# A change to a kernel

A Trainium2 kernel in raw Bass. Each change is traced through the code before it is run; then its result is given, and at the end why.

## The kernel

This version passes the check below. Parts that the changes do not touch are left out, as marked.

~~~python
import itertools
from contextlib import ExitStack
import concourse.bass as bass
from concourse import mybir
F32 = mybir.dt.float32
BF16 = mybir.dt.bfloat16
I32 = mybir.dt.int32
U32 = mybir.dt.uint32
F32R = mybir.dt.float32r
ALU = mybir.AluOpType
ACT = mybir.ActivationFunctionType
AX = mybir.AxisListType.X
P = 128
BANK = 512
class Queue:
    def __init__(self, engine, step):
        self.run, self.step, self.steps, self.passed = engine, step, 0, {}
    def wait_ge(self, sem, value):
        if value > self.passed.get(id(sem), 0):
            self.run.wait_ge(sem, value)
            self.passed[id(sem)] = value
    def settle(self, ins):
        ins.then_inc(self.step, 1)
        self.steps += 1
        self.wait_ge(self.step, self.steps)
class Banks:
    def __init__(self, filled, emptied):
        self.filled, self.emptied = filled, emptied
        self.count, self.place = [0] * len(filled), {}
    def plan(self, key, bank):
        self.place[key] = (bank, self.count[bank])
        self.count[bank] += 1
    def at(self, *key):
        bank, n = self.place[key]
        return bank, self.filled[bank], self.emptied[bank], n
# ... lines 36 to 48 left out
def build_program(nc, io, shapes):
    B, S, D = shapes["x"]
    T = B * S
    KT = D // P
    NH = shapes["bi"][0]
    DH = D // NH
    NE, NG = shapes["gate_weight"][0], shapes["dominant"][0]
    FI = shapes["down_t"][1]
    CH, L = shapes["ssm"]
    HR = S // CH
    ER = shapes["gate_w"][1]
    FF = shapes["shared_w2"][0]
    CAP = max(1, int(1.0 * T / ER))
    TOKT = T // P
    ST = S // P
    BLK = 4
    NB = BLK * P
    EPS_LN, EPS_X = 1e-5, 1e-6
# ... lines 67 to 69 left out
    JH = GH * FI // P
    NV = NH * VW
    QUADS = NH // 4
    ROW = D + 8
    SPAD = -(-CAP // 8) * 8
    main = ExitStack()
    with main:
        named = {}
        def signal(name):
            if name not in named:
                named[name] = main.enter_context(nc.semaphore(name))
            return named[name]
# ... lines 82 to 85 left out
        sp = Queue(nc.sync, signal("sp_step"))
        psum = main.enter_context(nc.psum_tensor("psum", [P, 8 * BANK], F32))
        bank_t = [psum[:, i * BANK:(i + 1) * BANK] for i in range(8)]
        banks = Banks([signal(f"bank{i}_filled") for i in range(8)], [signal(f"bank{i}_emptied") for i in range(8)])
        x2_d = nc.dram_tensor("x2_scratch", [T, D], F32)
        q3_d = nc.dram_tensor("xn3_t_scratch", [D, T], F32)
        xn2_d = nc.dram_tensor("xn2_scratch", [T, D], F32)
        x3_d = nc.dram_tensor("x3_scratch", [T, D], F32)
        slots_d = nc.dram_tensor("slots_scratch", [ER * SPAD, D + 8], F32)
        kpad_d = nc.dram_tensor("ssm_padded_scratch", [CH, P - 1 + L + 1], F32)
        def sbuf(ctx, name, shape, dt=F32):
            return ctx.enter_context(nc.sbuf_tensor(name, shape, dt))
        ident = sbuf(main, "ident", [P, P])
        ident_b = sbuf(main, "ident_b", [P, P], BF16)
        minus_half = sbuf(main, "minus_half", [P, 2 * NH])
        bn = sbuf(main, "bn", [P, BLK, 6])
        mv = sbuf(main, "mv", [P, BLK, 2])
        rstd = sbuf(main, "rstd", [P, BLK])
# ... lines 104 to 108 left out
        pool.run.affine_select(out=ident[:, :], in_=ident[:, :], compare_op=ALU.not_equal,
                               fill=1.0, base=0, pattern=[[-1, P]], channel_multiplier=1).then_inc(ident_made, 1)
# ... lines 111 to 126 left out
        def product(out, lhs, rhs, first, last):
            pe.run.matmul(out, lhs[0], rhs[0], start=first, stop=False)
            pe.run.matmul(out, lhs[0], rhs[1], start=False, stop=False)
            return pe.run.matmul(out, lhs[1], rhs[0], start=False, stop=last)
        both = ExitStack()
        with both:
# ... lines 133 to 135 left out
            w_gate = [sb(f"w_gate_{c}", [P, KT, GH * FI], F32R) for c in "hl"]
            w_up = [sb(f"w_up_{c}", [P, KT, GH * FI], F32R) for c in "hl"]
            w_down = [sb(f"w_down_{c}", [P, JH, D], F32R) for c in "hl"]
            of_group = sb("of_group", [3 * NE, NG, FI], BF16)
            sel = sb("sel", [3 * NE, T], BF16)
            xn_t1 = [sb(f"xn_t_{c}", [P, KT, S], F32R) for c in "hl"]
            xn2 = sb("xn2", [P, ST, D])
            th = [sb(f"th{i}", [P, S]) for i in range(2)]
            a_t = [sb(f"a_t_{c}", [P, JH, S], F32R) for c in "hl"]
# ... lines 145 to 156 left out
            def weight_pieces(half, stages):
                for gl in range(GH):
                    v = stages[gl % len(stages)].rearrange("p (k n) -> p k n", k=KT)
                    cols = slice(gl * FI, (gl + 1) * FI)
# ... lines 161 to 197 left out
            def gate_up_pe(b, half, jl, xt):
                cols = slice(jl * P, (jl + 1) * P)
# ... lines 200 to 252 left out
            with one:
# ... lines 254 to 306 left out
                x_moved = [signal(f"x{i}_loaded_then_stored") for i in range(3)]
# ... lines 308 to 423 left out
                def tensor_attention():
                    pe.wait_ge(patterns_made, 4)
                    pe.wait_ge(group_ready, 1)
                    for name, b, *at in order:
# ... lines 428 to 482 left out
                        elif name == "weighted":
# ... lines 484 to 489 left out
                            terms = [(0, 0), (0, 1), (1, 0), (1, 1), (0, 2), (2, 0)]
# ... lines 491 to 884 left out
                def sync_attention():
# ... lines 886 to 913 left out
                    for name, b, *at in order:
# ... lines 915 to 922 left out
                        elif name == "store_x2":
# ... lines 924 to 926 left out
                            sp.run.dma_start(x2v[b], x_t[b % 3][:, :, :]).then_inc(x_moved[b % 3], 16)
                    sp.wait_ge(xn2_stored, 16 * B)
                    for i in range(3):
                        sp.wait_ge(x_moved[i], 32 * len(range(i, B, 3)))
# ... lines 931 to 935 left out
            nc.all_engine_barrier()
            two = ExitStack()
            with two:
# ... lines 939 to 1006 left out
                def scalar_second():
                    for piece, parts_of in weight_pieces(1, stages):
                        act.wait_ge(stage2_loaded[piece % 4], loaded_by(piece, 4))
                        for src, parts in parts_of:
                            act.run.copy(parts[0], src).then_inc(weight_high, 1)
                    for name, b, *at in order2:
                        if name == "turn":
                            for i in range(ST):
                                bank, filled, emptied, n = banks.at(name, b, i)
                                act.wait_ge(filled, n + 1)
                                if b >= 2:
                                    _, gate_filled, _, gate_n = banks.at("gate_up", b - 2, 1, JH - 1)
# ... lines 1019 to 1032 left out
                def vector_second():
                    for piece, parts_of in weight_pieces(1, stages):
                        dve.wait_ge(stage2_loaded[piece % 4], loaded_by(piece, 4))
                        for m, (src, parts) in enumerate(parts_of):
                            dve.wait_ge(weight_high, SPLITS + splits_before(piece) + m + 1)
                            dve.run.tensor_tensor(parts[1], src, parts[0].bitcast(F32), ALU.subtract).then_inc(weight_low, 1)
                    for name, b, *at in order2:
                        if name == "turn":
                            for i in range(ST):
# ... lines 1042 to 1044 left out
                                dve.run.tensor_tensor(xn_t2[b % 2][1][:, :, i * P:(i + 1) * P],
                                                      bank_t[bank].rearrange("p (k n) -> p k n", k=KT),
                                                      xn_t2[b % 2][0][:, :, i * P:(i + 1) * P].bitcast(F32),
                                                      ALU.subtract).then_inc(emptied, 1)
# ... lines 1049 to 1072 left out
                def sync_second():
                    for piece, _ in weight_pieces(1, stages):
# ... lines 1075 to 1077 left out
                    def fetch(b):
                        if b >= B:
                            return
                        if b >= 2:
                            for i in range(ST):
                                bank, filled, emptied, n = banks.at("turn", b - 2, i)
# ... lines 1084 to 1101 left out
                                bank, filled, emptied, n = banks.at(name, b, i)
                                sp.wait_ge(emptied, n + 1)
                            sp.run.dma_start(q3_d[:, b * S:(b + 1) * S].rearrange("(k p) n -> p k n", p=P),
                                             xn3_t[b % 2][:, :, :]).then_inc(q3_stored[b % 2], 16)
                    for i in range(3):
                        sp.wait_ge(xp_moved[i], 32 * len(range(i, B, 3)))
                    for i in range(2):
                        sp.wait_ge(q3_stored[i], 16 * len(range(i, B, 2)))
                tensor_second()
                scalar_second()
                vector_second()
                gpsimd_second()
# ... lines 1114 to 1394 stand in the diff
            gpsimd_convolution()
            sync_convolution()
        nc.all_engine_barrier()
        dd = ExitStack()
        with dd:
            def sbd(name, shape, dt=F32, ctx=dd):
                return sbuf(ctx, name, shape, dt)
            FT = FF // P
            HALF = SPAD // 2
            N7 = ER * TOKT
            NBLK = T // NB
            NT = -(-SPAD // P)
            BIG = 1 << 20
            PIECES = KT + FT
            w1_raw = sbd("w1_raw", [P, KT, 2 * FF])
            w2_raw = sbd("w2_raw", [P, FT, D])
            w1s = [[sbd(f"w1_{i}_{c}", [P, KT, 2 * FF], F32R) for c in "hl"] for i in range(2)]
            w2s = [[sbd(f"w2_{i}_{c}", [P, FT, D], F32R) for c in "hl"] for i in range(2)]
            sg = [sbd(f"sg{i}", [P, NB]) for i in range(2)]
            pr = sbd("pr", [P, NB])
            at1 = [sbd(f"at_{c}", [P, FT, NB], F32R) for c in "hl"]
            gw = [sbd(f"gw_{c}", [P, KT, ER], F32R) for c in "hl"]
            w_order = [(io["shared_w1"], io["shared_w2"])] + [(io["routed_w1"][e], io["routed_w2"][e]) for e in range(ER)]
# ... lines 1418 to 1431 left out
            def expert_piece_act(n, i):
# ... lines 1433 to 1438 left out
                act.run.copy(parts[0], src).then_inc(expert_high, 1)
            def expert_piece_dve(n, i):
# ... lines 1441 to 1443 left out
                dve.run.tensor_tensor(parts[1], src, parts[0].bitcast(F32), ALU.subtract).then_inc(expert_low, 1)
            def plan_hidden(call, f, half_):
                banks.plan(("hidden", call, f, half_), 2 * f + half_)
            def hidden_pe(call, n, f, half_, c0, w, xt):
# ... lines 1448 to 1450 left out
                cols = slice(half_ * FF + f * P, half_ * FF + (f + 1) * P)
# ... lines 1452 to 1459 left out
            def hidden_split_act(call, f, c0, w, at_, out_key):
# ... lines 1461 to 1465 left out
                act.run.copy(at_[0][:, f, c0:c0 + w], pr[:, 0:w]).then_inc(hidden_high, 1)
            def hidden_dve(call, f, c0, w, at_):
# ... lines 1468 to 1472 left out
                dve.run.tensor_tensor(pr[:, 0:w], sg[f][:, 0:w], bank_t[bank][:, 0:w], ALU.mult).then_inc(emptied, 1)
                dve.wait_ge(emptied, m + 1)
                dve.wait_ge(hidden_high, call * FT + f + 1)
                dve.run.tensor_tensor(at_[1][:, f, c0:c0 + w], pr[:, 0:w], at_[0][:, f, c0:c0 + w].bitcast(F32),
                                      ALU.subtract).then_inc(hidden_low, 1)
            tok = ExitStack()
            with tok:
# ... lines 1480 to 1500 left out
                base = sbd("base", [P, ER], ctx=tok)
# ... lines 1502 to 1531 left out
                def shared_sections():
                    section = [("tile", 1, j) for j in range(BLK)]
                    for blk in range(NBLK):
                        n = blk * BLK + BLK
                        for s in range(2 * FT + 1):
# ... lines 1537 to 1540 left out
                            turned = s < BLK and n + s < TOKT
# ... lines 1542 to 1627 left out
                def tile_split_act(run, i):
# ... lines 1629 to 1631 left out
                    if run == 0 and blk >= 2:
                        _, f_, _, m = banks.at("logits", blk - 2)
                        act.wait_ge(f_, m + 1)
                    elif run == 1 and blk < 2:
                        _, f_, _, m = banks.at("logits", NBLK - 2 + blk)
                        act.wait_ge(f_, m + 1)
                    elif run == 1:
                        _, f_, _, m = banks.at("hidden", blk - 2, FT - 1, 0)
# ... lines 1640 to 1673 left out
                def vector_shared():
# ... lines 1675 to 1693 left out
                    def count(limit, op, into):
# ... lines 1695 to 1707 left out
                    for name, *at in order3:
# ... lines 1709 to 1778 left out
                        elif name == "out_add":
# ... lines 1780 to 1784 left out
                            dve.run.tensor_tensor(x3i[i % 3][:, :], x3i[i % 3][:, :], bank_t[bank], ALU.add).then_inc(emptied, 1)
# ... lines 1786 to 1804 left out
                def sync_shared():
                    sp.run.dma_start(gw_raw[:, :, :], io["gate_w"].rearrange("(k p) n -> p k n", p=P)).then_inc(gate_loaded, 16)
                    sp.run.dma_start(eb[:, :], io["expert_bias"].rearrange("(a n) -> a n", a=1).broadcast_to([P, ER])
                                     ).then_inc(gate_loaded, 16)
                    for name, *at in order3:
                        if name == "weights" and at[1] == 0:
                            load_expert(at[0])
                        elif name == "out":
# ... lines 1813 to 1815 left out
                            sp.run.dma_start(x3i[i % 3][:, :], x3_d[i * P:(i + 1) * P, :]).then_inc(x3_moved[i % 3], 16)
                        elif name == "out_add":
# ... lines 1818 to 1820 left out
                            sp.run.dma_start(io["out"][i * P:(i + 1) * P, :], x3i[i % 3][:, :]).then_inc(x3_moved[i % 3], 16)
                    for i in range(3):
                        sp.wait_ge(x3_moved[i], 32 * len(range(i, TOKT, 3)))
                    sp.wait_ge(scattered, 16 * 2 * TOKT)
# ... lines 1825 to 1839 left out
            nc.all_engine_barrier()
            ex_ = ExitStack()
            with ex_:
# ... lines 1843 to 1891 left out
                def scalar_experts():
                    for name, e, i in order4:
                        if name == "turn":
# ... lines 1895 to 1897 left out
                            if e >= 2:
                                _, f_, _, m_ = banks.at("hidden", NBLK + 2 * (e - 2) + 1, FT - 1, 0)
                                act.wait_ge(f_, m_ + 1)
                            act.run.copy(xte[e % 2][0][:, :, i * P:i * P + n], turned_view(bank, n)).then_inc(slots_high, 1)
# ... lines 1902 to 1908 left out
                def vector_experts():
                    for name, e, i in order4:
                        if name == "turn":
# ... lines 1912 to 1915 left out
                            dve.run.tensor_tensor(xte[e % 2][1][:, :, i * P:i * P + n], turned_view(bank, n),
                                                  xte[e % 2][0][:, :, i * P:i * P + n].bitcast(F32), ALU.subtract).then_inc(emptied, 1)
# ... lines 1918 to 1922 left out
                        elif name == "routed":
# ... lines 1924 to 1928 left out
                            dve.run.tensor_scalar(yg[i % 3][0:n, :], bank_t[bank][0:n, :], xg[q][0:n, D + 1 + e:D + 2 + e], None,
                                                  ALU.mult).then_inc(emptied, 1)
                def gpsimd_experts():
                    for name, e, i in order4:
                        if name == "routed":
# ... lines 1934 to 1939 left out
                            pool.run.indirect_dma_start(
                                out=io["out"][:, :],
                                out_offset=bass.IndirectOffsetOnAxis(ap=xg[q][0:n, D:D + 1].bitcast(U32), axis=0),
                                in_=yg[i % 3][0:n, :], in_offset=None, bounds_check=T + P - 1, oob_is_err=True,
                                compute_op=ALU.add).then_inc(out_added[i % 3], 16)
# ... lines 1945 to 1962 left out
                scalar_experts()
                vector_experts()
                gpsimd_experts()
                sync_experts()
        nc.all_engine_barrier()
def kernel(**inputs):
    import numpy as np
    import concourse.bacc as bacc
    from concourse.bass_utils import run_bass_kernel_spmd
    a = {k: np.asarray(v) for k, v in inputs.items()}
    B, S, D = a["x"].shape
    T = B * S
# ... lines 1975 to 1984 stand in the diff
        "gate_weight_t": np.ascontiguousarray(a["L0_ffn_gate_weight"].T),
        "gate_up_t": np.ascontiguousarray(a["L0_ffn_gate_up_proj"].transpose(0, 2, 1)),
        "down_t": np.ascontiguousarray(a["L0_ffn_down_proj"].transpose(0, 2, 1)),
        "merge": a["L0_ffn_merge_groups"], "dominant": a["L0_ffn_dominant_experts"],
        "ssm": a["L1_xattn_ssm_kernel"], "skip": a["L1_xattn_D"],
        "gate_w": a["L1_ffn_gate_w"], "expert_bias": a["L1_ffn_expert_bias"],
        "shared_w1": a["L1_ffn_shared_w1"][0], "shared_w2": a["L1_ffn_shared_w2"][0],
        "routed_w1": a["L1_ffn_routed_w1"], "routed_w2": a["L1_ffn_routed_w2"],
    }
    arrays = {k: np.ascontiguousarray(v) for k, v in arrays.items()}
    nc = bacc.Bacc("TRN2", target_bir_lowering=False, num_devices=1)
    io = {k: nc.dram_tensor("in_" + k, list(v.shape), mybir.dt.from_np(v.dtype), kind="ExternalInput").ap()
          for k, v in arrays.items()}
    io["out"] = nc.dram_tensor("out_x", [T + 128, D], F32, kind="ExternalOutput").ap()
    shapes = {k: v.shape for k, v in arrays.items()}
    shapes["x"] = (B, S, D)
    shapes["gate_weight"] = a["L0_ffn_gate_weight"].shape
    build_program(nc, io, shapes)
    r = run_bass_kernel_spmd(nc, [{"in_" + k: v for k, v in arrays.items()}], core_ids=[0])
    return r.results[0]["out_x"][:T].reshape(B, S, D)
~~~

## The check

Each version is built for the chip and then run in the instruction-level simulator with its race detector on. The run must end, and the outputs must be finite and agree with the reference within bounds. A version can fail by a data race, a semaphore race, a deadlock, NaN or inf, wrong values, a read of memory that it has not written, or a refusal by the build. The simulator fills memory that was never written with NaN and refuses most reads of bytes that still belong to an earlier tile. The race detector takes semaphore waits and drains, with what follows from them, as order. Queue order serves between TensorE's matmuls and transposes, except in the row-tile case below; on another engine it does not order a compute instruction's write after an earlier compute instruction's read, whatever the distance. It also counts as data races, when nothing orders them, two engines on one PSUM bank and 32-partition quadrant, reads included; two matmuls from different row tiles of one tiling mode into one bank and quadrant; and two Pool instructions in which different Q7 cores both read or both write the same 16 partitions, the cores being counted from each operand's start partition. A wait on an engine's compute instruction covers its earlier compute instructions. Most reads of SBUF or PSUM bytes last written under another tensor's name are refused, padding included.

## Change 1, to the kernel above

~~~diff
--- before.py
+++ after.py
@@ -1114,281 +1114,300 @@
                 sync_second()
             nc.all_engine_barrier()
         late = main.enter_context(ExitStack())
-        store = sbuf(late, "store", [P, max(KT * T, TOKT * ROW)])
-        rows = store[:, 0:TOKT * ROW].rearrange("p (t c) -> p t c", c=ROW)
+        rows = sbuf(late, "rows", [P, TOKT, ROW])
         HB = B // 2
+        KB = KT * HB
         NP_ = HR * (HR // 2) + HR // 2
-        EARLY = 4
-        units = ([(h, 0) for h in range(EARLY)] + [(h, i) for h in range(EARLY, CH) for i in range(2)]
-                 + [(h, 1) for h in range(EARLY)])
-        uses = [h for n, (h, i) in enumerate(units) if n == 0 or units[n - 1][0] != h]
-        use_of = list(itertools.accumulate(int(n > 0 and units[n - 1][0] != h) for n, (h, i) in enumerate(units)))
-        N = len(units)
-        last_unit = {use_of[n]: n for n in range(N)}
+        UG = CH // 2
+        N = 2 * CH
+        NG_ = N // 2
+        TILES = TOKT // BLK
         cc = ExitStack()
         with cc:
             def sbc(name, shape, dt=F32):
                 return sbuf(cc, name, shape, dt)
-            cr = store[:, 0:KT * T].rearrange("p (k n) -> p k n", k=KT)
-            qo = sbc("qo", [P, KT, T])
-            toep_raw = [sbc(f"toep_raw{i}", [P, L]) for i in range(2)]
-            toep = [[sbc(f"toep{i}_{c}", [P, L], F32R) for c in "hl"] for i in range(2)]
-            kxs = [sbc(f"kx{i}", [P, KT * HB, 12]) for i in range(2)]
-            kv_raw = [sbc(f"kv_raw{i}", [P, KT * HB, NP_]) for i in range(2)]
-            kv = [[sbc(f"kv{i}_{c}", [P, KT * HB, NP_], F32R) for c in "hl"] for i in range(2)]
-            qx = sbc("qx", [P, KT, HB, 16])
-            yf = [sbc(f"yf{i}", [P, KT, HB, HR, HR]) for i in range(2)]
+            q_half = [sbc(f"q_half{i}", [P, KT, HB * S]) for i in range(2)]
+            toep = [sbc(f"toep{i}", [P, L]) for i in range(3)]
+            kx = [sbc(f"kx{i}", [P, 2 * KB, 12]) for i in range(2)]
+            kv = [sbc(f"kv{i}", [P, 2 * KB, NP_]) for i in range(2)]
+            qx = [sbc(f"qx{i}", [P, 2, KB, 16]) for i in range(2)]
+            yx = [sbc(f"yx{i}", [P, KB, 11 * 4]) for i in range(2)]
+            terms = [sbc(f"terms{i}", [P, KB, HR, HR]) for i in range(2)]
             fill = sbc("fill", [P, ROW])
             less_mean = sbc("less_mean", [P, BLK])
-            xl3 = [sbc(f"xl3_{i}", [P, 2, D]) for i in range(3)]
-            xl3 += [y[:, :, :, :, :].rearrange("p k b d j -> p (k b d j)")[:, i * 2 * D:(i + 1) * 2 * D].rearrange(
-                "p (t c) -> p t c", t=2) for y in yf for i in range(KT * HB * HR * HR // (2 * D))]
-            NX = len(xl3)
-            G = TOKT // 2
-            ct = io["ctx_rev"].rearrange("(k p) n -> p k n", p=P)
+            x_own = sbc("x_own", [P, BLK, D])
+            x_late = [a[:, :, :].rearrange("p n c -> p (n c)")[:, 0:BLK * D].rearrange("p (t c) -> p t c", t=BLK)
+                      for a in kv]
+            x_late += [a[:, :, :, :].rearrange("p n j c -> p (n j c)").rearrange("p (t c) -> p t c", t=BLK) for a in terms]
+            HT = TILES // 2
+            xl_of = [x_own[:, :, :]] * HT + x_late
             qd = q3_d[:, :].rearrange("(k p) n -> p k n", p=P)
-            x2p = x2_d[:, :].rearrange("(g t p) d -> g p t d", p=P, t=2)
-            x3p = x3_d[:, :].rearrange("(g t p) d -> g p t d", p=P, t=2)
+            x2p = x2_d[:, :].rearrange("(g t p) d -> g p t d", p=P, t=BLK)
+            x3p = x3_d[:, :].rearrange("(g t p) d -> g p t d", p=P, t=BLK)
             fill_zeroed = signal("fill_zeroed")
             fill_made = signal("fill_made")
             fill_stored = signal("fill_stored")
-            context_loaded = [signal(f"context_loaded{i}") for i in range(2)]
+            kx_loaded = [signal(f"kx_loaded{i}") for i in range(2)]
             query_loaded = [signal(f"query_loaded{i}") for i in range(2)]
-            toep_loaded = [signal(f"toep_loaded{i}") for i in range(2)]
-            toep_high = signal("toep_high")
-            toep_low = signal("toep_low")
-            extended = signal("rows_extended")
+            toep_loaded = [signal(f"toep_loaded{i}") for i in range(3)]
+            squared = signal("pairs_squared")
             multiplied = signal("pairs_multiplied")
-            pairs_high = signal("pairs_high")
-            pairs_low = signal("pairs_low")
             convolved = signal("convolved")
-            unfolded = signal("unfolded")
+            copied = signal("convolved_copied")
+            near_done = signal("near_terms_done")
+            crossed = signal("crossed_terms_done")
             windowed = signal("query_windowed")
-            summed = signal("pairs_summed")
-            rows_moved = [signal(f"rows{i}_loaded_then_stored") for i in range(NX)]
+            summed = signal("terms_summed")
+            turned = signal("tokens_turned")
+            tiles_added = signal("tokens_added")
+            own_moved = signal("x_own_loaded_then_stored")
+            late_moved = [signal(f"x_late{i}_loaded_then_stored") for i in range(HT)]
             row_norm_variance = signal("row_norm_variance")
+            row_norm_scale = signal("row_norm_scale")
             row_norm_inverse = signal("row_norm_inverse")
             row_normalised = signal("row_normalised")
             numbered = signal("rows_numbered")
-            for g in range(G):
-                for j in range(2):
-                    banks.plan(("residual", g, j), (2 * g + j) % 4)
-            splits_at = [n for n in range(N) if (n == 0 or use_of[n] != use_of[n - 1]) and use_of[n] + 1 < len(uses)]
+            turns = []
+            for n in range(N):
+                turns.append(("unit", n))
+                if n >= CH and (n - CH) % (CH // HT) == 2:
+                    turns.append(("tiles", (n - CH) // (CH // HT)))
+            turns += [("tiles", HT + r) for r in range(HT)]
+            set_of = {turn: i % 2 for i, turn in enumerate(turns)}
+            before_of = {turn: (turns[i - 2] if i >= 2 else None) for i, turn in enumerate(turns)}
+            def x_moved(r):
+                return (own_moved, 32 * r) if r < HT else (late_moved[r - HT], 0)
+            def set_4d(turn):
+                s = set_of[turn]
+                return psum[:, s * KT * BANK:(s + 1) * KT * BANK].rearrange("p (n c) -> p n c", c=64)
+            def window(tile, offset, steps):
+                return bass.AP(tile.tensor, tile.offset + offset, [list(tile.ap[0])] + steps)
             def tensor_convolution():
-                for n in range(N):
-                    u = use_of[n]
-                    w = toep[u % 2]
-                    pe.wait_ge(toep_low, u + 1)
-                    pe.wait_ge(pairs_low, n + 1)
-                    pe.wait_ge(unfolded, n - 1)
-                    for o in range(KT):
-                        t = bank_t[(n % 2) * KT + o]
-                        for k in range(o + 1):
-                            ins = product(t[:, 0:HB * NP_], [p[:, (o - k) * P:(o - k + 1) * P] for p in w],
-                                          [p[:, k * HB:(k + 1) * HB, :].rearrange("p b c -> p (b c)") for p in kv[n % 2]],
-                                          k == 0, k == o)
-                    ins.then_inc(convolved, 1)
-                pe.wait_ge(summed, N)
-                pe.wait_ge(unfolded, N)
-                for g in range(G):
-                    for j in range(2):
-                        bank, filled, emptied, m = banks.at("residual", g, j)
-                        pe.wait_ge(emptied, m)
-                        c = (2 * g + j) * P
-                        for k in range(KT):
-                            ins = pe.run.transpose(bank_t[bank][:, k * P:(k + 1) * P], qo[:, k, c:c + P], ident[:, :])
-                        ins.then_inc(filled, 1)
+                for turn in turns:
+                    kind, n = turn
+                    old = before_of[turn]
+                    if old and old[0] == "unit":
+                        pe.wait_ge(copied, old[1] + 1)
+                    elif old:
+                        pe.wait_ge(tiles_added, old[1] + 1)
+                    if kind == "unit":
+                        g, w = n // 2, toep[n % 3]
+                        pe.wait_ge(toep_loaded[n % 3], 16 * (n // 3 + 1))
+                        pe.wait_ge(squared, g + 1)
+                        pe.wait_ge(multiplied, g + 1)
+                        for o in range(KT):
+                            out = bank_t[set_of[turn] * KT + o].rearrange("p (b c) -> p b c", c=64)[:, :, 0:NP_]
+                            for k in range(o + 1):
+                                pairs = kv[g % 2][:, n % 2 * KB + k * HB:n % 2 * KB + (k + 1) * HB, :]
+                                ins = pe.run.matmul(out, w[:, (o - k) * P:(o - k + 1) * P], pairs, start=(k == 0), stop=(k == o))
+                        ins.then_inc(convolved, 1)
+                    else:
+                        half, r = n // HT, n % HT
+                        pe.wait_ge(summed, CH * (half + 1))
+                        for j in range(BLK):
+                            c = (r * BLK + j) * P
+                            for k in range(KT):
+                                ins = pe.run.transpose(bank_t[set_of[turn] * KT + j][:, k * P:(k + 1) * P],
+                                                       q_half[half][:, k, c:c + P], ident[:, :])
+                        ins.then_inc(turned, 1)
             def scalar_convolution():
-                def toep_split(u):
-                    act.wait_ge(toep_loaded[u % 2], 16 * (u // 2 + 1))
-                    if u >= 2:
-                        act.wait_ge(convolved, last_unit[u - 2] + 1)
-                    act.run.copy(toep[u % 2][0][:, :], toep_raw[u % 2][:, :]).then_inc(toep_high, 1)
-                def extend_rows(n):
-                    h, half = units[n]
-                    c = cr[:, :, half * HB * S:(half + 1) * HB * S].rearrange("p k (b h i) -> p k b h i", b=HB, i=HR)
-                    x = kxs[n % 2][:, :, :].rearrange("p (k b) i -> p k b i", k=KT)
-                    act.wait_ge(context_loaded[half], 16 * KT)
-                    act.wait_ge(multiplied, n - 1)
-                    act.run.copy(x[:, :, :, 0:HR], c[:, :, :, h, :])
-                    act.run.copy(x[:, :, :, HR:12], c[:, :, :, h, 0:4]).then_inc(extended, 1)
-                def split_products(n):
-                    act.wait_ge(multiplied, n + 1)
-                    act.wait_ge(convolved, n - 1)
-                    act.run.copy(kv[n % 2][0][:, :, :], kv_raw[n % 2][:, :, :]).then_inc(pairs_high, 1)
-                def unfold(n):
-                    f = yf[n % 2]
-                    y = psum[:, (n % 2) * KT * BANK:(n % 2 + 1) * KT * BANK].rearrange("p (o c) -> p o c", o=KT)[
-                        :, :, 0:HB * NP_].rearrange("p o (b c) -> p o b c", b=HB)
-                    act.wait_ge(convolved, n + 1)
-                    act.wait_ge(summed, n - 1)
-                    act.run.copy(f[:, :, :, 0:4, :].rearrange("p o b d j -> p o b (d j)"), y[:, :, :, 0:32])
-                    for c in range(2):
-                        act.run.copy(f[:, :, :, 4, 4 * c:4 * c + 4], y[:, :, :, 32:36])
-                    for d in range(5, 8):
-                        c = 8 - d
-                        act.run.copy(f[:, :, :, d, 0:c], y[:, :, :, c * 8 + d:c * 8 + 8])
-                        ins = act.run.copy(f[:, :, :, d, c:8], y[:, :, :, c * 8:c * 8 + 8 - c])
-                    ins.then_inc(unfolded, 1)
-                def normalise(g):
-                    act.wait_ge(row_norm_inverse, g + 1)
-                    act.wait_ge(summed, N)
-                    act.wait_ge(pairs_low, N)
+                def prepare(g):
+                    half, h = g // UG, 2 * (g % UG)
+                    act.wait_ge(kx_loaded[g % 2], 16 * (g // 2 + 1))
+                    act.wait_ge(convolved, 2 * (g - 1))
+                    near = kv[g % 2][:, :, 0:4 * HR].rearrange("p n (i d) -> p n i d", d=4)
+                    act.run.activation(near[:, :, :, 0], kx[g % 2][:, :, 0:HR], ACT.Square).then_inc(squared, 1)
+                    act.wait_ge(query_loaded[half], 16 * KT)
+                    act.wait_ge(crossed, 2 * (g - 1))
+                    act.wait_ge(near_done, 2 * (g - 1))
+                    q = q_half[half][:, :, :].rearrange("p k (b n) -> p (k b) n", b=HB)[:, :, h * HR:(h + 2) * HR].rearrange(
+                        "p n (u i) -> p u n i", u=2)
+                    act.run.copy(qx[g % 2][:, :, :, 0:HR], q)
+                    act.run.copy(qx[g % 2][:, :, :, HR:15], q[:, :, :, 0:HR - 1]).then_inc(windowed, 1)
+                def copy_unit(n):
+                    y = set_4d(("unit", n))
+                    act.wait_ge(near_done, n + 1)
+                    act.wait_ge(crossed, n - 1)
+                    act.run.copy(yx[n % 2][:, :, 12:44], y[:, :, 0:4 * HR])
+                    act.run.copy(yx[n % 2][:, :, 0:12], y[:, :, 20:4 * HR]).then_inc(copied, 1)
+                def normalise(r):
+                    act.wait_ge(row_norm_inverse, r + 1)
                     act.wait_ge(numbered, 1)
-                    for j in range(2):
-                        i = g % 2 * 2 + j
-                        ins = act.run.activation(rows[:, 2 * g + j, 0:D], xl3[g % NX][:, j, :], ACT.Identity,
-                                                 bias=less_mean[:, i:i + 1])
-                    act.settle(ins)
-                    for j in range(2):
-                        i = g % 2 * 2 + j
-                        ins = act.run.activation(rows[:, 2 * g + j, 0:D], rows[:, 2 * g + j, 0:D], ACT.Identity,
-                                                 scale=rstd[:, i:i + 1])
+                    for j in range(BLK):
+                        ins = act.run.activation(rows[:, r * BLK + j, 0:D], xl_of[r][:, j, :], ACT.Identity,
+                                                 bias=less_mean[:, j:j + 1], scale=rstd[:, j:j + 1])
                     ins.then_inc(row_normalised, 1)
-                toep_split(0)
-                extend_rows(0)
-                extend_rows(1)
-                split_products(0)
-                extend_rows(2)
-                for n in range(N + 1):
-                    if n + 1 < N:
-                        split_products(n + 1)
-                    if n > 0:
-                        unfold(n - 1)
-                    if n + 3 < N:
-                        extend_rows(n + 3)
-                    if n in splits_at:
-                        toep_split(use_of[n] + 1)
-                for g in range(G):
-                    normalise(g)
+                prepare(0)
+                for turn in turns:
+                    kind, n = turn
+                    if kind == "unit":
+                        if n % 2 == 0 and n // 2 + 1 < NG_:
+                            prepare(n // 2 + 1)
+                        copy_unit(n)
+                        if n >= CH and (n - CH) % (CH // HT) == 5:
+                            normalise((n - CH) // (CH // HT))
+                    elif n >= HT:
+                        normalise(n)
             def vector_convolution():
                 dve.run.memset(fill[:, :], 0.0).then_inc(fill_zeroed, 1)
-                def toep_split(u):
-                    dve.wait_ge(toep_loaded[u % 2], 16 * (u // 2 + 1))
-                    dve.wait_ge(toep_high, u + 1)
-                    dve.run.tensor_tensor(toep[u % 2][1][:, :], toep_raw[u % 2][:, :], toep[u % 2][0][:, :].bitcast(F32),
-                                          ALU.subtract).then_inc(toep_low, 1)
-                def sum_pairs(n):
-                    h, half = units[n]
-                    f = yf[n % 2]
-                    qv = qo[:, :, half * HB * S:(half + 1) * HB * S].rearrange("p k (b h i) -> p k b h i", b=HB, i=HR)
-                    dve.wait_ge(query_loaded[half], 16 * KT)
-                    dve.run.tensor_copy(qx[:, :, :, 0:8], qv[:, :, :, h, :])
-                    dve.settle(dve.run.tensor_copy(qx[:, :, :, 8:15], qv[:, :, :, h, 0:7]))
-                    dve.wait_ge(unfolded, n + 1)
-                    base = qx[:, :, :, :]
-                    win = bass.AP(base.tensor, base.offset, [list(base.ap[0]), [16, KT * HB], [1, 8], [1, 8]])
-                    fv = f[:, :, :, :, :].rearrange("p o b d j -> p (o b) d j")
-                    dve.settle(dve.run.tensor_tensor(fv, fv, win, ALU.mult))
-                    dve.run.tensor_reduce(qv[:, :, :, h, :], f[:, :, :, :, :].rearrange("p o b d j -> p o b j d"),
-                                          AX, ALU.add).then_inc(summed, 1)
-                    dve.wait_ge(summed, n + 1)
-                def add_residual(g):
-                    x = xl3[g % NX]
-                    for j in range(2):
-                        bank, filled, emptied, m = banks.at("residual", g, j)
-                        dve.wait_ge(filled, m + 1)
-                        dve.wait_ge(rows_moved[g % NX], 32 * (g // NX) + 16)
-                        dve.run.tensor_tensor(x[:, j, :], x[:, j, :], bank_t[bank], ALU.add).then_inc(emptied, 1)
-                    dve.wait_ge(emptied, m + 1)
-                    s = slice(g % 2 * 2, g % 2 * 2 + 2)
-                    dve.wait_ge(row_normalised, g - 1)
-                    for j in range(2):
-                        ins = dve.run.bn_stats(bn[:, g % 2 * 2 + j, :], x[:, j, :])
+                def near_terms(n):
+                    g = n // 2
+                    y = set_4d(("unit", n))
+                    q = qx[g % 2][:, n % 2, :, :]
+                    f = terms[n % 2][:, :, :, :]
+                    dve.wait_ge(convolved, n + 1)
+                    dve.wait_ge(windowed, g + 1)
+                    dve.wait_ge(summed, n - 1)
+                    dve.run.tensor_tensor(f[:, :, :, 0:4], y[:, :, 0:4 * HR].rearrange("p n (i d) -> p n i d", d=4),
+                                          window(q, 0, [[16, KB], [1, HR], [1, 4]]), ALU.mult)
+                    far = y[:, :, 4 * HR:NP_]
+                    dve.run.tensor_tensor(window(f, 4, [[HR * HR, KB], [4 * HR, 2], [HR, 4]]),
+                                          far.unsqueeze(2).broadcast_to([P, KB, 2, 4]),
+                                          window(q, 4, [[16, KB], [4, 2], [1, 4]]), ALU.mult).then_inc(near_done, 1)
+                def sum_terms(n):
+                    half, h = n // CH, n % CH
+                    dve.wait_ge(near_done, n + 1)
+                    dve.wait_ge(crossed, n + 1)
+                    q = q_half[half][:, :, :].rearrange("p k (b n) -> p (k b) n", b=HB)[:, :, h * HR:(h + 1) * HR]
+                    dve.run.tensor_reduce(q, terms[n % 2][:, :, :, :], AX, ALU.add).then_inc(summed, 1)
+                def add_residual(r):
+                    x = xl_of[r]
+                    moved, count = x_moved(r)
+                    dve.wait_ge(turned, r + 1)
+                    dve.wait_ge(moved, count + 16)
+                    for j in range(BLK):
+                        ins = dve.run.tensor_tensor(x[:, j, :], x[:, j, :], bank_t[set_of["tiles", r] * KT + j], ALU.add)
+                    ins.then_inc(tiles_added, 1)
+                def statistics(r):
+                    dve.wait_ge(tiles_added, r + 1)
+                    dve.wait_ge(row_normalised, r)
+                    for j in range(BLK):
+                        ins = dve.run.bn_stats(bn[:, j, :], xl_of[r][:, j, :])
                     dve.settle(ins)
-                    for j in range(2):
-                        ins = dve.run.bn_aggr(mv[:, g % 2 * 2 + j, :], bn[:, g % 2 * 2 + j, :])
+                    for j in range(BLK):
+                        ins = dve.run.bn_aggr(mv[:, j, :], bn[:, j, :])
                     dve.settle(ins)
-                    dve.run.tensor_scalar(less_mean[:, s], mv[:, s, 0], -1.0, None, ALU.mult)
-                    dve.run.tensor_scalar(rstd[:, s], mv[:, s, 1], EPS_LN, None, ALU.add).then_inc(row_norm_variance, 1)
-                toep_split(0)
-                for n in range(N + 1):
-                    if n > 0:
-                        sum_pairs(n - 1)
-                    if n in splits_at:
-                        toep_split(use_of[n] + 1)
-                for g in range(G):
-                    add_residual(g)
+                    dve.run.tensor_scalar(less_mean[:, :], mv[:, :, 0], -1.0, None, ALU.mult)
+                    dve.run.tensor_scalar(rstd[:, :], mv[:, :, 1], EPS_LN, None, ALU.add).then_inc(row_norm_variance, 1)
+                for turn in turns:
+                    kind, n = turn
+                    if kind == "unit":
+                        near_terms(n)
+                        if n > 0:
+                            sum_terms(n - 1)
+                        if n >= CH and (n - CH) % (CH // HT) == 3:
+                            statistics((n - CH) // (CH // HT))
+                        if n == N - 1:
+                            sum_terms(n)
+                    else:
+                        add_residual(n)
+                        if n >= HT:
+                            statistics(n)
             def gpsimd_convolution():
                 pool.wait_ge(fill_zeroed, 1)
                 pool.run.iota(fill[:, D:D + 1].bitcast(I32), pattern=[[0, 1]], base=T, channel_multiplier=1).then_inc(fill_made, 1)
-                def pair_products(n):
-                    kx = kxs[n % 2]
-                    pool.wait_ge(extended, n + 1)
-                    pool.wait_ge(pairs_low, n - 1)
-                    base = kx[:, :, :]
-                    near = bass.AP(base.tensor, base.offset, [list(base.ap[0]), [12, KT * HB], [1, 4], [1, HR]])
-                    out = kv_raw[n % 2][:, :, 0:4 * HR].rearrange("p n (d i) -> p n d i", d=4)
-                    pool.run.tensor_tensor(out, kx[:, :, 0:HR].unsqueeze(2).broadcast_to([P, KT * HB, 4, HR]), near, ALU.mult)
-                    pool.run.tensor_tensor(kv_raw[n % 2][:, :, 4 * HR:], kx[:, :, 0:4], kx[:, :, 4:8], ALU.mult
-                                           ).then_inc(multiplied, 1)
-                def split_products(n):
-                    raw, (hi, lo) = kv_raw[n % 2], kv[n % 2]
-                    pool.wait_ge(pairs_high, n + 1)
-                    pool.wait_ge(multiplied, n + 1)
-                    pool.run.tensor_tensor(lo[:, :, :], raw[:, :, :], hi[:, :, :].bitcast(F32), ALU.subtract).then_inc(pairs_low, 1)
-                for n in range(2):
-                    pair_products(n)
-                split_products(0)
-                for n in range(N):
-                    if n + 2 < N:
-                        pair_products(n + 2)
-                    if n + 1 < N:
-                        split_products(n + 1)
-                pool.wait_ge(extended, N)
+                def pair_products(g):
+                    k, out = kx[g % 2][:, :, :], kv[g % 2][:, :, :]
+                    pool.wait_ge(kx_loaded[g % 2], 16 * (g // 2 + 1))
+                    pool.wait_ge(convolved, 2 * (g - 1))
+                    pool.run.tensor_tensor(window(out, 1, [[NP_, 2 * KB], [4, HR], [1, 3]]),
+                                           k[:, :, 0:HR].unsqueeze(3).broadcast_to([P, 2 * KB, HR, 3]),
+                                           window(k, 1, [[12, 2 * KB], [1, HR], [1, 3]]), ALU.mult)
+                    pool.run.tensor_tensor(out[:, :, 4 * HR:NP_], k[:, :, 0:4], k[:, :, 4:8], ALU.mult).then_inc(multiplied, 1)
+                def crossed_terms(n):
+                    g = n // 2
+                    pool.wait_ge(copied, n + 1)
+                    pool.wait_ge(windowed, g + 1)
+                    pool.wait_ge(summed, n - 1)
+                    pool.run.tensor_tensor(window(terms[n % 2][:, :, :, :], 5, [[HR * HR, KB], [HR, HR], [1, 3]]),
+                                           window(yx[n % 2][:, :, :], 3, [[44, KB], [4, HR], [3, 3]]),
+                                           window(qx[g % 2][:, n % 2, :, :], 5, [[16, KB], [1, HR], [1, 3]]),
+                                           ALU.mult).then_inc(crossed, 1)
+                def inverse(r):
+                    pool.wait_ge(row_norm_variance, r + 1)
+                    pool.run.tensor_tensor(rstd[:, :], rstd[:, :], minus_half[:, 0:BLK], ALU.pow).then_inc(row_norm_scale, 1)
+                    pool.wait_ge(row_norm_scale, r + 1)
+                    pool.run.tensor_tensor(less_mean[:, :], less_mean[:, :], rstd[:, :], ALU.mult).then_inc(row_norm_inverse, 1)
+                pair_products(0)
                 pool.run.iota(rows[:, :, D:D + 1].bitcast(I32), pattern=[[P, TOKT], [0, 1]], base=0,
                               channel_multiplier=1).then_inc(numbered, 1)
-                for g in range(G):
-                    s = slice(g % 2 * 2, g % 2 * 2 + 2)
-                    pool.wait_ge(row_norm_variance, g + 1)
-                    pool.run.tensor_tensor(rstd[:, s], rstd[:, s], minus_half[:, 0:2], ALU.pow).then_inc(row_norm_inverse, 1)
+                for turn in turns:
+                    kind, n = turn
+                    if kind == "unit":
+                        if n % 2 == 0 and n // 2 + 1 < NG_:
+                            pair_products(n // 2 + 1)
+                        crossed_terms(n)
+                        if n >= CH and (n - CH) % (CH // HT) == 4:
+                            inverse((n - CH) // (CH // HT))
+                    elif n >= HT:
+                        inverse(n)
             def sync_convolution():
-                def fetch_toep(u):
-                    if u >= 2:
-                        sp.wait_ge(toep_low, u - 1)
-                    row = kpad_d[uses[u]:uses[u] + 1, :]
-                    sp.run.dma_start(toep_raw[u % 2][:, :], bass.AP(row.tensor, row.offset, [[1, P], [1, L]])
-                                     ).then_inc(toep_loaded[u % 2], 16)
-                fetch_toep(0)
-                for half in range(2):
+                def fetch_pairs(g):
+                    if g >= 2:
+                        sp.wait_ge(squared, g - 1)
+                        sp.wait_ge(multiplied, g - 1)
+                    sp.run.dma_start(kx[g % 2][:, :, :], io["ctx_pairs"][g].rearrange("p (n c) -> p n c", c=12)
+                                     ).then_inc(kx_loaded[g % 2], 16)
+                def fetch_toep(n):
+                    if n >= N:
+                        return
+                    if n >= 3:
+                        sp.wait_ge(convolved, n - 2)
+                    row = kpad_d[n % CH:n % CH + 1, :]
+                    sp.run.dma_start(toep[n % 3][:, :], bass.AP(row.tensor, row.offset, [[1, P], [1, L]])
+                                     ).then_inc(toep_loaded[n % 3], 16)
+                def fetch_queries(half):
                     cols = slice(half * HB * S, (half + 1) * HB * S)
                     for k in range(KT):
-                        sp.run.dma_start(cr[:, k, cols], ct[:, k, cols]).then_inc(context_loaded[half], 16)
-                    for k in range(KT):
-                        sp.run.dma_start(qo[:, k, cols], qd[:, k, cols]).then_inc(query_loaded[half], 16)
-                    if half == 0:
-                        fetch_toep(1)
+                        sp.run.dma_start(q_half[half][:, k, :], qd[:, k, cols]).then_inc(query_loaded[half], 16)
+                def fetch_x2(r):
+                    moved, count = x_moved(r)
+                    if 0 < r < HT:
+                        sp.wait_ge(moved, count)
+                        sp.wait_ge(row_normalised, r)
+                    elif HT <= r < HT + 2:
+                        sp.wait_ge(convolved, N)
+                    elif r >= HT + 2:
+                        sp.wait_ge(summed, N)
+                    sp.run.dma_start(xl_of[r], x2p[r]).then_inc(moved, 16)
+                def store_x3(r):
+                    moved, count = x_moved(r)
+                    sp.wait_ge(tiles_added, r + 1)
+                    sp.run.dma_start(x3p[r], xl_of[r]).then_inc(moved, 16)
+                fetch_pairs(0)
+                fetch_toep(0)
+                fetch_queries(0)
+                fetch_toep(1)
+                fetch_pairs(1)
+                fetch_toep(2)
                 fills = 0
                 for n in range(N):
-                    if n in splits_at and use_of[n] + 2 < len(uses):
-                        fetch_toep(use_of[n] + 2)
-                    if n == 2 * EARLY:
+                    if n == 4:
+                        fetch_queries(1)
+                    if n == 8:
                         sp.wait_ge(fill_made, 1)
                         for s0 in range(0, ER * SPAD, P):
                             m = min(P, ER * SPAD - s0)
                             sp.run.dma_start(slots_d[s0:s0 + m, :], fill[0:m, :]).then_inc(fill_stored, 16)
                             fills += 1
                         sp.run.dma_start(io["out"][T:T + P, :], fill[:, 0:D]).then_inc(fill_stored, 16)
-                def fetch_x2(g):
-                    if g < G:
-                        if 3 <= g < NX:
-                            sp.wait_ge(summed, N)
-                        if g >= NX:
-                            sp.wait_ge(rows_moved[g % NX], 32 * (g // NX))
-                            sp.wait_ge(row_normalised, g - NX + 1)
-                        sp.run.dma_start(xl3[g % NX][:, :, :], x2p[g]).then_inc(rows_moved[g % NX], 16)
-                for g in range(NX):
-                    fetch_x2(g)
-                for g in range(G + 1):
-                    if g < G:
-                        bank, filled, emptied, m = banks.at("residual", g, 1)
-                        sp.wait_ge(emptied, m + 1)
-                        sp.run.dma_start(x3p[g], xl3[g % NX][:, :, :]).then_inc(rows_moved[g % NX], 16)
-                    if g > 0:
-                        fetch_x2(g + NX - 1)
+                    if n % 2 == 0 and n // 2 + 2 < NG_:
+                        fetch_pairs(n // 2 + 2)
+                    fetch_toep(n + 3)
+                    if n >= CH - 1:
+                        m, p = divmod(n - CH, CH // HT)
+                        if p == CH // HT - 1 and m + 1 < HT:
+                            fetch_x2(m + 1)
+                        if p == 4:
+                            store_x3(m)
+                for r in range(HT, TILES):
+                    fetch_x2(r)
+                for r in range(HT, TILES):
+                    store_x3(r)
                 sp.wait_ge(fill_stored, 16 * (fills + 1))
-                for i in range(NX):
-                    sp.wait_ge(rows_moved[i], 32 * len(range(i, G, NX)))
+                sp.wait_ge(own_moved, 32 * HT)
+                for moved in late_moved:
+                    sp.wait_ge(moved, 32)
             tensor_convolution()
             scalar_convolution()
             vector_convolution()
@@ -1975,10 +1994,12 @@
     NH = a["L0_xattn_bi"].shape[0]
     ctx = a["ctx_2048"].reshape(T, D)
     ctx_t = np.ascontiguousarray(ctx.T)
+    CH = a["L1_xattn_ssm_kernel"].shape[0]
+    pairs = ctx_t.reshape(D // 128, 128, 2, B // 2, CH // 2, 2, S // CH)[:, ::-1].transpose(2, 4, 1, 5, 0, 3, 6)
     arrays = {
         "x": a["x"].reshape(T, D),
         "ctx_t": ctx_t,
-        "ctx_rev": np.ascontiguousarray(ctx_t.reshape(D // 128, 128, T)[:, ::-1, :]).reshape(D, T),
+        "ctx_pairs": np.concatenate([pairs, pairs[..., 0:4]], axis=-1).reshape(CH, 128, -1),
         "ctx_v": np.concatenate([ctx.reshape(T, NH, D // NH), np.ones((T, NH, 1), ctx.dtype)], axis=2).reshape(T, -1),
         "w_if": np.concatenate([a["L0_xattn_Wi"], a["L0_xattn_Wf"]], axis=1),
         "bi": a["L0_xattn_bi"], "bf": a["L0_xattn_bf"], "ln_scale": a["L0_xattn_ln_scale"],
~~~

### Trace

1. The hunks in order.
   - `store` becomes the tensor `rows`. `cr`, `qo`, the F32R splits, `yf`, the unfolding and the `residual` bank plans go.
   - New or changed SBUF names are `q_half`, `toep` (3), `kx`, `kv`, `qx`, `yx`, `terms` and `x_own`, plus views `x_late` of `kv` and `terms`.
   - New semaphores include `squared`, `copied`, `near_done`, `crossed`, `turned`, `tiles_added`, `own_moved` and `late_moved`.
   - A `turns` list alternates two PSUM sets of four banks.
   - All five engine programs are rewritten. The host replaces `ctx_rev` with `ctx_pairs`.

2. Shapes. `k=KT` over a 512-column bank with `i * P` slices gives KT=4, D=512. Old slices of 32 and 36 give HR=8, NP_=36. `c=64` gives 8 groups per bank, so HB=8, B=16, KB=32. T is not printed; four `x_late` views and the `r >= HT + 2` branch fit T=4096: CH=32, N=64, NG_=32, TILES=8, HT=4. `kv` has 64·36=2304 words and `terms` 32·64=2048, enough for BLK·D=2048.

3. Does it fit? In bytes: rows 66560, q_half 65536, toep 6144, kx 6144, kv 18432, qx 8192, yx 11264, terms 16384, fill 2080, less_mean 16, x_own 8192, sum 208944. The old sum at the same T is 207920. The usable partition is about 212992 by the Trainium skill's SBUF page. About 4048 remain; printed main tensors (ident 512, ident_b 256, bn 96, mv 32, rstd 16, minus_half 8·NH) take about 1 KiB. Lines 104 to 108 are left out, so the total cannot be closed, but growth is 1024 bytes and nothing printed exceeds the room.

4. Is the host layout right? Axes (k,p,half,b,pair,u,i) transpose to (half,pair,p,u,k,b,i), then 12 wide with the first four repeated. Group g = half·16+pair; inside, n=(u k b), 64 entries. The matmul slices `n % 2 * KB + k * HB`, which agrees. Partitions are reversed as before.

5. Are the products and windows right? `kv[4i+d]` is x[i]x[i+d]: ACT writes d=0, Pool d=1..3 reading up to index 10 of 12, and columns 32..35 hold distance 4. `near_terms` makes terms[j,d]=pair(j,j+d)·q[j+d]. Far terms land at 4+32a+8b with q[4+4a+b]. For d=5+e the needed pair is i=(j+e-3) mod 8 at distance 3-e. In `yx`, shifted by three i's, that address is 4(j+e)+3-e = 3+4j+3e, exactly the window; its maximum is 37 of 44. The `qx` maximum is 14, and entry 15 is never read. The old unfolding gave the same values.

6. Can a buffer be overwritten early?
   - `kx`: fetch g waits `squared` and `multiplied` at g-1, both readers of g-2.
   - `kv`: both writers wait `convolved, 2 * (g - 1)`.
   - `toep`: fetch n waits `convolved, n - 2`, unit n-3.
   - `qx`: waits crossed and near_done at 2(g-1).
   - `yx`: waits crossed n-1. `terms`: both writers wait summed n-1.
   - `q_half`: the reduce follows near_done, which follows windowed.
   
   ACT and Pool fill `kv` at once, but in distinct words. Each increment sits on the last instruction, and a wait covers earlier ones.

7. Do engines meet in a PSUM bank? Unit n: DVE reads after `convolved`, ACT copies only after `near_done, n + 1`, and PE reuses the set after `copied` of two turns before. Tile turns are released by `tiles_added`. DVE on tile 0's set runs while ACT may read unit 34 in the other set. Each bank holds one accumulation at a time with start at k=0, and only columns 0..35 of each 64 are read. No unordered pair remains.

8. Operand legality. Matmul operands are fp32 on both sides, with 288 moving columns in one bank. DVE takes one PSUM input plus SBUF in `near_terms`; Pool touches only SBUF. All operands start at partition 0, so Pool cores match. Views have at most three free dimensions. `minus_half[:, 0:4]` fits since QUADS implies NH of at least 4.

9. Deadlock, start and middle.
   - Start: kx 0, toep 0, queries, toep 1, kx 1 and toep 2 go out unblocked. `prepare(0)` and `pair_products(0)` let unit 0 run.
   - At even n, `prepare(n/2+1)` waits crossed n, which needs copy_unit(n-1), already issued. Pool has issued crossed n-1 before its pair_products.
   - Tile 0 follows unit 34: PE waits summed 32, and DVE has issued sum 33. `divmod(-1, 8)` is (-1,7), so fetch_x2(0) goes at n=31.
   - Then statistics at 35, inverse at 36, normalise at 37, store at n=36, fetch_x2(1) at n=39, tile 1 after 42. At n=39 sync needs only convolved 40, which precedes tile 1.

10. The last trip. Unit 63 issues sum 62 and 63. Loads 4 and 5 wait convolved 64 before covering `kv`; 6 and 7 wait summed 64 before covering `terms`. Tiles 4, 5, 6 and 7 alternate sets, and row_normalised releases each next statistics. The counts `own_moved` 32·4 and each `late_moved` 32 are met.

11. Normalisation. rstd becomes the power, then less_mean = -mean·rstd after a wait on `row_norm_scale`. ACT's x·rstd + bias is right. `statistics(r)` waits row_normalised r, so single copies of bn, mv, rstd and less_mean are not overwritten early. Reloading `x_own` waits for both store and normalise.

12. Are `rows` columns D+1 to D+7 now unwritten where `cr` once wrote them? For the last tile they start at 31·520+513=16633, beyond `cr`'s 16384, so the passing code already got no bytes from `cr` there. Any reader had to be served by later writes, which the diff leaves alone. The suspicion falls.

13. Removing the `residual` plans lowers the later bank counts and their increments together. Hidden reuse of a signal name cannot be read from the print.

14. No fault follows. The riskiest access is the x2 load over `kv` and `terms`, closed by `sp.wait_ge(convolved, N)` and `sp.wait_ge(summed, N)`. The residual doubt is space and unseen names. The forecast is a pass.

Verdict before the run: it passes the check (chance of passing: 80 in 100).

### Result

The version passed the check. It also gave the right result on a Trainium2 chip.

## Why change 1 passed

A near version failed with a data race:

~~~text
PsumBankConflict: PSUM bank conflict (core 0): Activation READ(psum) and the earlier DVE READ(psum) both use PSUM bank 0, partitions 0-31, and nothing orders them: the earlier instruction is DVE instruction #2330 and engine Activation is only synchronized with DVE instructions through #2328.
Prior Instruction I-25814 : DVE TensorTensor out=[dt.float32@terms0_set+4:[[2048, 128], [8, 256]]] in=[dt.float32@psum_set+32:[[4096, 128], [64, 32], [0, 2], [1, 4]], dt.float32@qx0_set+4:[[1024, 128], [16, 32], [1, 8]]] op=AluOpType.mult  update:S[near_terms_done]++1
[cut]
~~~

From that version to this one:

~~~diff
--- before.py
+++ after.py
@@ -1189,5 +1189,4 @@
                     if old and old[0] == "unit":
                         pe.wait_ge(copied, old[1] + 1)
-                        pe.wait_ge(near_done, old[1] + 1)
                     elif old:
                         pe.wait_ge(tiles_added, old[1] + 1)
@@ -1228,5 +1227,5 @@
                 def copy_unit(n):
                     y = set_4d(("unit", n))
-                    act.wait_ge(convolved, n + 1)
+                    act.wait_ge(near_done, n + 1)
                     act.wait_ge(crossed, n - 1)
                     act.run.copy(yx[n % 2][:, :, 12:44], y[:, :, 0:4 * HR])
@@ -1415,4 +1414,5 @@
             gpsimd_convolution()
             sync_convolution()
+        nc.all_engine_barrier()
         dd = ExitStack()
         with dd:
~~~

The place where it could most easily have broken is the shared read of one PSUM set. For each unit, `near_terms` on DVE and `copy_unit` on ACT both read `set_4d(("unit", n))`.

The check's rule counts two engines on one bank and quadrant as a data race when nothing orders them, reads included. The Trainium skill's PSUM page says that ScalarE and VectorE reads there collide on the chip.

In the near version `copy_unit` waited for `convolved, n + 1`. That ordered it after PE but not after DVE. The message names two reads of bank 0, partitions 0-31. Its DVE side is the far-term multiply at `psum_set+32`, the one that increments `near_terms_done`. The ACT instruction is cut off, but the two copies in `copy_unit` are the only ACT reads of PSUM in `scalar_convolution`.

This version has `act.wait_ge(near_done, n + 1)`. `near_done` is incremented by the second of the two multiplies, and a wait covers earlier instructions of that engine, so both DVE reads have finished before ACT reads.

PE could then lose its own `near_done` wait. It waits for `copied, old[1] + 1`, and `copied` now follows `near_done`. The next `near_terms` on that set waits for `convolved`, which PE raises only after `copied`, or, across a tiles turn, after `tiles_added` as well. The third hunk puts `nc.all_engine_barrier()` after this phase; it does not order the two reads, which both lie inside the phase.

The trace in hindsight. Step 7 decided it: it quotes `near_done, n + 1` as what keeps ACT off the bank until DVE has read it, which is the line the near version lacked.

Step 9 is false in "At n=39 sync needs only convolved 40". At that trip `fetch_x2(1)` also waits for `own_moved` 32 and `row_normalised` 1. Both come from tile 0, whose store is issued at n=36 and whose normalise follows unit 37, so no cycle forms.

The sum of 208944 bytes, the old 207920 and the growth of 1024 recount correctly. Step 3 rested on left-out lines 104 to 108, and step 13 left hidden reuse of signal names open. The pass settles that the space fits and that no such reuse breaks the check.

To carry over. When a change lets ACT and DVE both read a matmul result from the same PSUM bank and quadrant, check that one reader waits for the other and not only for the matmul. A wait by PE on both readers orders only the bank's reuse.
